# A DLRM top tower with hand-written semaphores: table gathers, PE transposes, grouped pairwise products through a DRAM scratch, and a three-layer MLP over eight 256-sample pairs

A Trainium2 kernel in raw Bass, reviewed for correctness before it was run.

## The reference

~~~python
import numpy as np
import jax
import jax.numpy as jnp
def _softmax(x, axis=-1):
    return jax.nn.softmax(x, axis=axis)
def _gelu(x):
    return jax.nn.gelu(x, approximate=True)
def _silu(x):
    return jax.nn.silu(x)
def _sigmoid(x):
    return jax.nn.sigmoid(x)
def _layernorm(x, axis=-1, eps=1e-05):
    m = jnp.mean(x, axis=axis, keepdims=True)
    v = jnp.var(x, axis=axis, keepdims=True)
    return (x - m) / jnp.sqrt(v + eps)
def _scatter_add(tgt, idx, src, axis=0):
    return tgt.at[idx].add(src)
def _segment_sum(src, seg, n):
    return jax.ops.segment_sum(src, seg, n)
kernel_name = 'mk_dlrm_tower_d1_rec_r8_e66ad3'
def setup_inputs(seed: int=0):
    np.random.seed(seed)
    _w = jnp.asarray
    def _rec_inputs():
        import jax
        import jax.numpy as jnp
        _tk = jax.random.key(seed)
        ids = jnp.stack([jax.random.randint(jax.random.fold_in(_tk, 200 + f), (2048,), 0, v, jnp.int32) for f, v in enumerate([12500, 1250, 1250, 1250, 1000, 1000, 1250, 12500, 12500, 125000, 12500, 1000, 1250, 1000, 12500, 12500, 1000, 1250, 1000, 12500, 1000, 1250, 1000, 1000, 12500, 1250])], axis=1)
        tbl_0 = 0.05 * jax.random.normal(jax.random.fold_in(_tk, 500 + 0), (12500, 128), jnp.float32)
        tbl_1 = 0.05 * jax.random.normal(jax.random.fold_in(_tk, 500 + 1), (1250, 128), jnp.float32)
        tbl_2 = 0.05 * jax.random.normal(jax.random.fold_in(_tk, 500 + 2), (1250, 128), jnp.float32)
        tbl_3 = 0.05 * jax.random.normal(jax.random.fold_in(_tk, 500 + 3), (1250, 128), jnp.float32)
        tbl_4 = 0.05 * jax.random.normal(jax.random.fold_in(_tk, 500 + 4), (1000, 128), jnp.float32)
        tbl_5 = 0.05 * jax.random.normal(jax.random.fold_in(_tk, 500 + 5), (1000, 128), jnp.float32)
        tbl_6 = 0.05 * jax.random.normal(jax.random.fold_in(_tk, 500 + 6), (1250, 128), jnp.float32)
        tbl_7 = 0.05 * jax.random.normal(jax.random.fold_in(_tk, 500 + 7), (12500, 128), jnp.float32)
        tbl_8 = 0.05 * jax.random.normal(jax.random.fold_in(_tk, 500 + 8), (12500, 128), jnp.float32)
        tbl_9 = 0.05 * jax.random.normal(jax.random.fold_in(_tk, 500 + 9), (125000, 128), jnp.float32)
        tbl_10 = 0.05 * jax.random.normal(jax.random.fold_in(_tk, 500 + 10), (12500, 128), jnp.float32)
        tbl_11 = 0.05 * jax.random.normal(jax.random.fold_in(_tk, 500 + 11), (1000, 128), jnp.float32)
        tbl_12 = 0.05 * jax.random.normal(jax.random.fold_in(_tk, 500 + 12), (1250, 128), jnp.float32)
        tbl_13 = 0.05 * jax.random.normal(jax.random.fold_in(_tk, 500 + 13), (1000, 128), jnp.float32)
        tbl_14 = 0.05 * jax.random.normal(jax.random.fold_in(_tk, 500 + 14), (12500, 128), jnp.float32)
        tbl_15 = 0.05 * jax.random.normal(jax.random.fold_in(_tk, 500 + 15), (12500, 128), jnp.float32)
        tbl_16 = 0.05 * jax.random.normal(jax.random.fold_in(_tk, 500 + 16), (1000, 128), jnp.float32)
        tbl_17 = 0.05 * jax.random.normal(jax.random.fold_in(_tk, 500 + 17), (1250, 128), jnp.float32)
        tbl_18 = 0.05 * jax.random.normal(jax.random.fold_in(_tk, 500 + 18), (1000, 128), jnp.float32)
        tbl_19 = 0.05 * jax.random.normal(jax.random.fold_in(_tk, 500 + 19), (12500, 128), jnp.float32)
        tbl_20 = 0.05 * jax.random.normal(jax.random.fold_in(_tk, 500 + 20), (1000, 128), jnp.float32)
        tbl_21 = 0.05 * jax.random.normal(jax.random.fold_in(_tk, 500 + 21), (1250, 128), jnp.float32)
        tbl_22 = 0.05 * jax.random.normal(jax.random.fold_in(_tk, 500 + 22), (1000, 128), jnp.float32)
        tbl_23 = 0.05 * jax.random.normal(jax.random.fold_in(_tk, 500 + 23), (1000, 128), jnp.float32)
        tbl_24 = 0.05 * jax.random.normal(jax.random.fold_in(_tk, 500 + 24), (12500, 128), jnp.float32)
        tbl_25 = 0.05 * jax.random.normal(jax.random.fold_in(_tk, 500 + 25), (1250, 128), jnp.float32)
        _rk = jax.random.fold_in(_tk, 7)
        r_dense_features = -0.000520686 + 1.00062 * jax.random.normal(jax.random.fold_in(_rk, 101), (2048, 128), jnp.float32)
        W_top1 = 0.0405887 * jax.random.normal(jax.random.fold_in(_tk, 801), (607, 512), jnp.float32)
        W_top2 = 0.0441942 * jax.random.normal(jax.random.fold_in(_tk, 802), (512, 256), jnp.float32)
        W_top3 = 0.0625 * jax.random.normal(jax.random.fold_in(_tk, 803), (256, 1), jnp.float32)
        b_top1 = jnp.zeros((512,), jnp.float32)
        b_top2 = jnp.zeros((256,), jnp.float32)
        return (r_dense_features, ids, tbl_0, tbl_1, tbl_2, tbl_3, tbl_4, tbl_5, tbl_6, tbl_7, tbl_8, tbl_9, tbl_10, tbl_11, tbl_12, tbl_13, tbl_14, tbl_15, tbl_16, tbl_17, tbl_18, tbl_19, tbl_20, tbl_21, tbl_22, tbl_23, tbl_24, tbl_25, W_top1, b_top1, W_top2, b_top2, W_top3)
    r_dense_features, ids, tbl_0, tbl_1, tbl_2, tbl_3, tbl_4, tbl_5, tbl_6, tbl_7, tbl_8, tbl_9, tbl_10, tbl_11, tbl_12, tbl_13, tbl_14, tbl_15, tbl_16, tbl_17, tbl_18, tbl_19, tbl_20, tbl_21, tbl_22, tbl_23, tbl_24, tbl_25, W_top1, b_top1, W_top2, b_top2, W_top3 = _rec_inputs()
    def _L0_rec_setup():
        import jax, jax.numpy as jnp
        import numpy as np
        F = 26
        B, D = (2048, 128)
        _IU0, _IU1 = np.triu_indices(F + 1, k=1)
        _IU0 = jnp.asarray(_IU0)
        _IU1 = jnp.asarray(_IU1)
        key = jax.random.key(seed)
        k1, k2 = jax.random.split(key)
        dense_features = jax.random.normal(k1, (B, D), dtype=jnp.float32)
        sparse_features = jax.random.normal(k2, (B, F, D), dtype=jnp.float32)
        return {'dense_features': dense_features, 'sparse_features': sparse_features}
    _L0_rec_all = _L0_rec_setup()
    _L0_rec_in = {k: v for k, v in _L0_rec_all.items() if k in ()}
    del _L0_rec_all
    return {'r_dense_features': r_dense_features, 'ids': ids, 'tbl_0': tbl_0, 'tbl_1': tbl_1, 'tbl_2': tbl_2, 'tbl_3': tbl_3, 'tbl_4': tbl_4, 'tbl_5': tbl_5, 'tbl_6': tbl_6, 'tbl_7': tbl_7, 'tbl_8': tbl_8, 'tbl_9': tbl_9, 'tbl_10': tbl_10, 'tbl_11': tbl_11, 'tbl_12': tbl_12, 'tbl_13': tbl_13, 'tbl_14': tbl_14, 'tbl_15': tbl_15, 'tbl_16': tbl_16, 'tbl_17': tbl_17, 'tbl_18': tbl_18, 'tbl_19': tbl_19, 'tbl_20': tbl_20, 'tbl_21': tbl_21, 'tbl_22': tbl_22, 'tbl_23': tbl_23, 'tbl_24': tbl_24, 'tbl_25': tbl_25, 'W_top1': W_top1, 'b_top1': b_top1, 'W_top2': W_top2, 'b_top2': b_top2, 'W_top3': W_top3}
def reference(r_dense_features, ids, tbl_0, tbl_1, tbl_2, tbl_3, tbl_4, tbl_5, tbl_6, tbl_7, tbl_8, tbl_9, tbl_10, tbl_11, tbl_12, tbl_13, tbl_14, tbl_15, tbl_16, tbl_17, tbl_18, tbl_19, tbl_20, tbl_21, tbl_22, tbl_23, tbl_24, tbl_25, W_top1, b_top1, W_top2, b_top2, W_top3):
    import jax
    import jax.numpy as jnp
    def _L0_rec_ref(dense_features, sparse_features):
        import jax, jax.numpy as jnp
        import numpy as np
        F = 26
        B, D = (2048, 128)
        _IU0, _IU1 = np.triu_indices(F + 1, k=1)
        _IU0 = jnp.asarray(_IU0)
        _IU1 = jnp.asarray(_IU1)
        combined = jnp.concatenate([dense_features[:, None, :], sparse_features], axis=1)
        interactions = jnp.einsum('bfd,bgd->bfg', combined, combined)
        interactions_flat = interactions[:, _IU0, _IU1]
        return jnp.concatenate([dense_features, interactions_flat], axis=1)
    e = jnp.stack([tbl_0[ids[:, 0]], tbl_1[ids[:, 1]], tbl_2[ids[:, 2]], tbl_3[ids[:, 3]], tbl_4[ids[:, 4]], tbl_5[ids[:, 5]], tbl_6[ids[:, 6]], tbl_7[ids[:, 7]], tbl_8[ids[:, 8]], tbl_9[ids[:, 9]], tbl_10[ids[:, 10]], tbl_11[ids[:, 11]], tbl_12[ids[:, 12]], tbl_13[ids[:, 13]], tbl_14[ids[:, 14]], tbl_15[ids[:, 15]], tbl_16[ids[:, 16]], tbl_17[ids[:, 17]], tbl_18[ids[:, 18]], tbl_19[ids[:, 19]], tbl_20[ids[:, 20]], tbl_21[ids[:, 21]], tbl_22[ids[:, 22]], tbl_23[ids[:, 23]], tbl_24[ids[:, 24]], tbl_25[ids[:, 25]]], axis=1)
    z = _L0_rec_ref(r_dense_features, e)
    z = z.reshape(z.shape[0], -1)
    h = jnp.concatenate([z, r_dense_features], axis=1)
    h = jnp.maximum(h @ W_top1 + b_top1, 0.0)
    h = jnp.maximum(h @ W_top2 + b_top2, 0.0)
    y = h @ W_top3
    return y
_drawn_inputs = setup_inputs
def setup_inputs(seed=0):
    import zlib
    import numpy as np
    out = dict(_drawn_inputs(seed))
    spreads = {'b_top1': (0.0, 0.1), 'b_top2': (0.0, 0.1)}
    factors = {}
    for name, (base, spread) in spreads.items():
        noise = np.random.default_rng([zlib.crc32(name.encode()), seed]).standard_normal(out[name].shape)
        drawn = base * np.exp(spread * noise) if base else spread * noise
        out[name] = jnp.asarray(drawn.astype(out[name].dtype))
    for name, factor in factors.items():
        out[name] = (out[name] * factor).astype(out[name].dtype)
    return out
~~~

## The kernel

A first version; none has passed the check yet.

The kernel computes the whole tower in fp32. GpSimd gathers embedding rows, TensorE transposes them, and one matmul per group of four samples forms their 27 by 27 product blocks. The blocks go through the DRAM tensor `square`, from which strided reads pull each of the 351 distinct pairs once, in an order that the host also gives to the rows of `W_top1`. The two dense row blocks of `W_top1` are summed once, and the MLP of pair i-1 runs inside the transposes of pair i, with every engine in its own loop and ordered by monotone semaphores.

~~~python
from contextlib import ExitStack
import concourse.bass as bass
from concourse import mybir
F32 = mybir.dt.float32
I32 = mybir.dt.int32
U32 = mybir.dt.uint32
ALU = mybir.AluOpType
ACT = mybir.ActivationFunctionType
B, D, F = 2048, 128, 26
C = F + 1
T = 128
PAIR = 2 * T
NP = B // PAIR
N1, N2 = 512, 256
QUAD = 4
NQ = -(-F // QUAD)
SLOT = 32
GS = T // 4
GB = 4
NG = GS // GB
MG = 3 * SLOT + C
BLK = 4 * C
HALF = C // 2
RPC = 9
KP = RPC * HALF
NCH = C * HALF // KP
M1, M2 = N1 // 128, N2 // 128
def pair_rows():
    rows = [(C + 1) * p + k for p in range(C - 1) for k in range(1, HALF + 1)]
    return rows + [(C + 1) * p + HALF + 1 for p in range(HALF)]
def program(nc, x_t, ids, tables, w_dense, w_pairs, b1, w2, b2, w3, out):
    ctx = ExitStack()
    with ctx:
        def sb(name, shape, dt=F32):
            return ctx.enter_context(nc.sbuf_tensor(name, shape, dt))
        def ps(name, shape):
            return ctx.enter_context(nc.psum_tensor(name, shape, F32))
        def sem(name):
            return ctx.enter_context(nc.semaphore(name))
        square = nc.dram_tensor("square", (C * C, PAIR), F32, kind="Internal").ap()
        ident = sb("ident", [128, 128])
        index = [sb(f"index{a}", [T, F], I32) for a in range(2)]
        rows = [sb(f"rows{a}", [T, F, D]) for a in range(2)]
        feats = [sb(f"feats{a}", [D, GS, 4, SLOT]) for a in range(2)]
        prods = [sb(f"prods{a}", [MG, BLK, GS]) for a in range(2)]
        pairs = sb("pairs", [KP, NCH, PAIR])
        dense = sb("dense", [D, B])
        h1 = sb("h1", [128, M1, PAIR])
        h2 = sb("h2", [128, M2, PAIR])
        wd = sb("wd", [D, 2, N1])
        wdense = sb("wdense", [D, N1])
        wpairs = sb("wpairs", [KP, NCH, N1])
        w2s = sb("w2s", [128, M1, N2])
        w3s = sb("w3s", [128, M2])
        b1s = sb("b1s", [128, M1])
        b2s = sb("b2s", [128, M2])
        y = sb("y", [1, B])
        p_tr = [ps(f"p_tr{k}", [128, QUAD, T]) for k in range(2)]
        p_gr = [ps(f"p_gr{k}", [128, 512]) for k in range(2)]
        p_mlp = [ps(f"p_mlp{k}", [128, 512]) for k in range(2)]
        s_ident = sem("s_ident")
        s_pad = sem("s_pad")
        s_dense = sem("s_dense")
        s_weights = sem("s_weights")
        s_wdense = sem("s_wdense")
        s_index = [sem(f"s_index{a}") for a in range(2)]
        s_rows = [[sem(f"s_rows{a}_{q}") for q in range(NQ)] for a in range(2)]
        s_turned = sem("s_turned")
        s_feats = sem("s_feats")
        s_fdense = sem("s_fdense")
        s_gram = sem("s_gram")
        s_prods = sem("s_prods")
        s_stored = [sem(f"s_stored{a}") for a in range(2)]
        s_pairs = sem("s_pairs")
        s_h1 = sem("s_h1")
        s_h1r = sem("s_h1r")
        s_h2 = sem("s_h2")
        s_h2r = sem("s_h2r")
        s_y = sem("s_y")
        s_yr = sem("s_yr")
        s_out = sem("s_out")
        s_passed = sem("s_passed")
        def quad(q):
            return range(QUAD * q, min(QUAD * q + QUAD, F))
        block = ctx.enter_context(nc.Block())
        @block.sync
        def _(sp):
            for a in range(2):
                sp.dma_start(index[a][:, :], ids[a * T:a * T + T, :]).then_inc(s_index[a], 16)
            sp.dma_start(dense[:, :], x_t).then_inc(s_dense, 16)
            sp.dma_start(wd[:, :, :], w_dense.rearrange("a d n -> d a n")).then_inc(s_weights, 16)
            sp.dma_start(wpairs[:, :, :], w_pairs.rearrange("c p n -> p c n")).then_inc(s_weights, 16)
            sp.dma_start(w2s[:, :, :], w2.rearrange("(k p) n -> p k n", p=128)).then_inc(s_weights, 16)
            sp.dma_start(w3s[:, :], w3).then_inc(s_weights, 16)
            sp.dma_start(b1s[:, :], b1).then_inc(s_weights, 16)
            sp.dma_start(b2s[:, :], b2).then_inc(s_weights, 16)
            def pair(i, first=False, last=False):
                for a in range(2):
                    if not last:
                        sp.wait_ge(s_turned, (2 * i + a + 1) * NQ)
                        sp.sem_inc(s_passed, 1)
                        sp.dma_start(index[a][:, :], ids[bass.ds((2 * i + 2 + a) * T, T), :])\
                          .then_inc(s_index[a], 16)
                    sp.wait_ge(s_prods, (2 * i + a + 1) * NG)
                    sp.sem_inc(s_passed, 1)
                    if not first and a == 0:
                        sp.wait_ge(s_pairs, 64 * i)
                    for j in range(4):
                        dst = square.rearrange("(f g) s -> f g s", g=C)
                        lo = a * T + j * GS
                        sp.dma_start(dst[:, :, lo:lo + GS],
                                     prods[a][SLOT * j:SLOT * j + C, C * j:C * j + C, :])\
                          .then_inc(s_stored[a], 16)
                for a in range(2):
                    sp.wait_ge(s_stored[a], 64 * i + 64)
                    sp.sem_inc(s_passed, 1)
                if not first:
                    sp.wait_ge(s_h1, M1 * i)
                for c in range(NCH):
                    n = min(RPC, C - 1 - c * RPC)
                    src = bass.AP(square.tensor, ((C + 1) * RPC * c + 1) * PAIR,
                                  [[(C + 1) * PAIR, n], [PAIR, HALF], [1, PAIR]])
                    sp.dma_start(pairs[0:n * HALF, c, :], src).then_inc(s_pairs, 16)
                src = bass.AP(square.tensor, (HALF + 1) * PAIR, [[(C + 1) * PAIR, HALF], [1, PAIR]])
                sp.dma_start(pairs[KP - HALF:KP, NCH - 1, :], src).then_inc(s_pairs, 16)
            pair(0, first=True)
            with sp.Fori(1, NP - 1) as i:
                pair(i)
            pair(NP - 1, last=True)
            sp.wait_ge(s_yr, NP)
            sp.dma_start(out, y[:, :]).then_inc(s_out, 16)
            sp.wait_ge(s_out, 16)
        @block.gpsimd
        def _(pool):
            pool.wait_ge(s_pad, 1)
            pool.affine_select(out=ident[:, :], in_=ident[:, :], compare_op=ALU.not_equal, fill=1.0,
                               base=0, pattern=[[-1, 128]], channel_multiplier=1).then_inc(s_ident, 1)
            def pair(i, first=False):
                for a in range(2):
                    pool.wait_ge(s_index[a], 16 * (i + 1))
                    for q in range(NQ):
                        if not first:
                            pool.wait_ge(s_turned, (2 * i + a - 2) * NQ + q + 1)
                            pool.sem_inc(s_passed, 1)
                        for f in quad(q):
                            pool.indirect_dma_start(
                                out=rows[a][:, f, :], out_offset=None, in_=tables[f],
                                in_offset=bass.IndirectOffsetOnAxis(
                                    ap=index[a][:, f:f + 1].bitcast(U32), axis=0),
                            ).then_inc(s_rows[a][q], 16)
            pair(0, first=True)
            with pool.Fori(1, NP) as i:
                pair(i)
        @block.tensor
        def _(pe):
            pe.wait_ge(s_ident, 1)
            pe.wait_ge(s_pad, 3)
            def turn(i, a, q):
                n = NQ * (2 * i + a) + q
                pe.wait_ge(s_rows[a][q], 16 * len(quad(q)) * (i + 1))
                if not (isinstance(n, int) and n < 2):
                    pe.wait_ge(s_feats, n - 1)
                for k, f in enumerate(quad(q)):
                    mm = pe.transpose(p_tr[(NQ * a + q) % 2][:, k, :], rows[a][:, f, :], ident[:, :])
                mm.then_inc(s_turned, 1)
            def gram(i, a):
                t = 2 * i + a
                pe.wait_ge(s_feats, NQ * (t + 1))
                pe.wait_ge(s_fdense, t + 1)
                for b in range(NG):
                    n = NG * t + b
                    if not (isinstance(n, int) and n < 2):
                        pe.wait_ge(s_prods, n - 1)
                    for k in range(GB):
                        group = feats[a][:, GB * b + k, :, :]
                        mm = pe.matmul(p_gr[b % 2][0:MG, BLK * k:BLK * k + BLK],
                                       group.rearrange("d j f -> d (j f)")[:, 0:MG], group[:, :, 0:C],
                                       start=True, stop=True)
                    mm.then_inc(s_gram, 1)
            def mlp(i, first=False):
                for m in range(M1):
                    if m >= 2:
                        pe.wait_ge(s_h1r, M1 * i + m - 1)
                    elif m == 0 and not first:
                        pe.wait_ge(s_yr, i)
                    cols = slice(128 * m, 128 * m + 128)
                    o = p_mlp[m % 2][:, 0:PAIR]
                    pe.matmul(o, wdense[:, cols], dense[:, bass.ds(i * PAIR, PAIR)], start=True, stop=False)
                    if m == 0:
                        pe.wait_ge(s_pairs, 64 * (i + 1))
                    for c in range(NCH):
                        mm = pe.matmul(o, wpairs[:, c, cols], pairs[:, c, :], start=False,
                                       stop=(c == NCH - 1))
                    mm.then_inc(s_h1, 1)
                pe.wait_ge(s_h1r, M1 * (i + 1))
                for m in range(M2):
                    for k in range(M1):
                        mm = pe.matmul(p_mlp[m % 2][:, 0:PAIR], w2s[:, k, 128 * m:128 * m + 128], h1[:, k, :],
                                       start=(k == 0), stop=(k == M1 - 1))
                    mm.then_inc(s_h2, 1)
                pe.wait_ge(s_h2r, M2 * (i + 1))
                for k in range(M2):
                    mm = pe.matmul(p_mlp[0][0:1, 0:PAIR], w3s[:, k:k + 1], h2[:, k, :], start=(k == 0),
                                   stop=(k == M2 - 1))
                mm.then_inc(s_y, 1)
            def pair(i, first=False, mlp_first=False):
                for q in range(NQ):
                    turn(i, 0, q)
                    if q == 2 and not first:
                        mlp(i - 1, first=mlp_first)
                gram(i, 0)
                for q in range(NQ):
                    turn(i, 1, q)
                gram(i, 1)
            pair(0, first=True)
            pe.wait_ge(s_weights, 96)
            pe.wait_ge(s_wdense, 1)
            pe.wait_ge(s_dense, 16)
            pair(1, mlp_first=True)
            with pe.Fori(2, NP) as i:
                pair(i)
            mlp(NP - 1)
        @block.scalar
        def _(act):
            def keep(i, a, q):
                n = NQ * (2 * i + a) + q
                act.wait_ge(s_turned, n + 1)
                k = len(quad(q))
                dst = feats[a][:, :, :, 1 + QUAD * q:1 + QUAD * q + k].rearrange("d g j f -> d f j g")
                src = p_tr[(NQ * a + q) % 2][:, 0:k, :].rearrange("d f (j g) -> d f j g", j=4)
                nc.scalar.activation(dst, src, ACT.Copy).then_inc(s_feats, 1)
            def keep_dense(i, a):
                src = dense[:, bass.ds((2 * i + a) * T, T)].rearrange("d (j g) -> d j g", j=4)
                nc.scalar.activation(feats[a][:, :, :, 0].rearrange("d g j -> d j g"), src,
                                     ACT.Copy).then_inc(s_fdense, 1)
            def mlp(i):
                for m in range(M1):
                    act.wait_ge(s_h1, M1 * i + m + 1)
                    nc.scalar.activation(h1[:, m, :], p_mlp[m % 2][:, 0:PAIR], ACT.Relu,
                                         bias=b1s[:, m:m + 1]).then_inc(s_h1r, 1)
                for m in range(M2):
                    act.wait_ge(s_h2, M2 * i + m + 1)
                    nc.scalar.activation(h2[:, m, :], p_mlp[m % 2][:, 0:PAIR], ACT.Relu,
                                         bias=b2s[:, m:m + 1]).then_inc(s_h2r, 1)
                act.wait_ge(s_y, i + 1)
                nc.scalar.activation(y[:, bass.ds(i * PAIR, PAIR)], p_mlp[0][0:1, 0:PAIR], ACT.Copy).then_inc(s_yr, 1)
            def pair(i, first=False):
                for a in range(2):
                    if not first:
                        act.wait_ge(s_gram, NG * (2 * i + a - 1))
                    keep_dense(i, a)
                    for q in range(NQ):
                        keep(i, a, q)
                        if a == 0 and q == 2 and not first:
                            mlp(i - 1)
            act.wait_ge(s_dense, 16)
            pair(0, first=True)
            act.wait_ge(s_weights, 96)
            with act.Fori(1, NP) as i:
                pair(i)
            mlp(NP - 1)
        @block.vector
        def _(dve):
            nc.vector.memset(ident[:, :], 0.0).then_inc(s_pad, 1)
            for a in range(2):
                nc.vector.memset(feats[a][:, :, :, C:], 0.0).then_inc(s_pad, 1)
            dve.wait_ge(s_weights, 96)
            nc.vector.tensor_tensor(wdense[:, :], wd[:, 0, :], wd[:, 1, :], ALU.add).then_inc(s_wdense, 1)
            def pair(i, first=False):
                for a in range(2):
                    t = 2 * i + a
                    if not first:
                        dve.wait_ge(s_stored[a], 64 * i)
                    for b in range(NG):
                        dve.wait_ge(s_gram, NG * t + b + 1)
                        src = p_gr[b % 2][0:MG, 0:GB * BLK].rearrange("p (g c) -> p c g", g=GB)
                        nc.vector.tensor_copy(prods[a][:, :, GB * b:GB * b + GB], src).then_inc(s_prods, 1)
            pair(0, first=True)
            with dve.Fori(1, NP) as i:
                pair(i)
def kernel(**inputs):
    import numpy as np
    import concourse.bacc as bacc
    from concourse.bass_utils import run_bass_kernel_spmd
    w1 = np.asarray(inputs["W_top1"])
    f, g = np.triu_indices(C, k=1)
    row_of = {(int(p), int(q)): D + n for n, (p, q) in enumerate(zip(f, g))}
    order = [row_of[tuple(sorted(divmod(r, C)))] for r in pair_rows()]
    arrays = {
        "in_x_t": np.ascontiguousarray(np.asarray(inputs["r_dense_features"]).T),
        "in_ids": np.ascontiguousarray(inputs["ids"]),
        "in_w_dense": np.ascontiguousarray(np.stack([w1[0:D], w1[D + len(f):]])),
        "in_w_pairs": np.ascontiguousarray(w1[order].reshape(NCH, KP, N1)),
        "in_b1": np.ascontiguousarray(np.asarray(inputs["b_top1"]).reshape(M1, 128).T),
        "in_w2": np.ascontiguousarray(inputs["W_top2"]),
        "in_b2": np.ascontiguousarray(np.asarray(inputs["b_top2"]).reshape(M2, 128).T),
        "in_w3": np.ascontiguousarray(np.asarray(inputs["W_top3"]).reshape(M2, 128).T),
    }
    for n in range(F):
        arrays[f"in_table_{n}"] = np.ascontiguousarray(inputs[f"tbl_{n}"])
    nc = bacc.Bacc("TRN2", target_bir_lowering=False, num_devices=1)
    ap = {k: nc.dram_tensor(k, a.shape, mybir.dt.from_np(a.dtype), kind="ExternalInput").ap()
          for k, a in arrays.items()}
    out = nc.dram_tensor("out_y", (B, 1), F32, kind="ExternalOutput").ap()
    program(nc, ap["in_x_t"], ap["in_ids"], [ap[f"in_table_{n}"] for n in range(F)], ap["in_w_dense"],
            ap["in_w_pairs"], ap["in_b1"], ap["in_w2"], ap["in_b2"], ap["in_w3"],
            out.rearrange("s a -> a s"))
    r = run_bass_kernel_spmd(nc, [arrays], core_ids=[0])
    return r.results[0]["out_y"]
~~~

## The check

The check is the build for the chip, then a run in the instruction-level simulator with its race detector on. The run must end, and the outputs must be finite and agree with the reference within bounds. The ways it can end:

A. it passes
B. a data race: two accesses to the same memory (SBUF, PSUM or DRAM) that nothing orders, a PSUM bank conflict among them
C. a semaphore race: a wait that different increments can meet, or an increment or clear that is not ordered with a wait and can change what the wait sees
D. deadlock or hang: instructions wait on each other for ever, whether the build finds the cycle, the simulator stops, or the run times out
E. NaN or inf turns up in an output or on the way
F. wrong values: finite, but they differ from the reference by more than the check allows
G. a read of memory that was never written or still holds another tile's data, or an access out of bounds
H. the build refuses the kernel: no space, an operand or instruction that the hardware rules do not allow, or a check of the builder such as low-precision accumulation
I. the chip stops the program with an error

## The review, before the run

**Pair selection (numerics).** Row `(C + 1) * p + k` of `square` is (p, p+k) when p+k < 27, and otherwise (p+1, p+k-27).
- The first form covers differences 1 to 13 and the second covers 15 to 26. The tail `(C + 1) * p + HALF + 1` covers 14.
- That is 338 + 13 = 351 rows, each pair once. The host sorts each pair before its lookup, so weights match.
- Chunks hold 9, 9 and 8 row groups, or 117, 117 and 104 partitions. The tail fills partitions 104 to 116.
- The highest source row is 713 of 729.
- Dense rows 0:128 and 479:607 are added into `wdense`, as the reference requires.

**Gather and index.** Each `s_rows[a][q]` gets 16 per gather, and PE waits for `16 * len(quad(q)) * (i + 1)`, the full count.
- The next gathers into those rows wait on `s_turned` for the same quad, so no later increment can meet that wait.
- `index[a]` is reloaded only after `(2 * i + a + 1) * NQ` turns, when every gather that reads it has landed.

**p_tr, two banks.** n = 7(2i+a)+q has the parity of `(NQ * a + q) % 2`. Turn n waits for `s_feats` >= n-1, so keep n-2 is done. Safe.

**feats.** `keep_dense` waits for `NG * (2 * i + a - 1)`, which means gram t-2 has finished with this buffer. Slots 27 to 31 are zeroed, and PE waits for `s_pad` >= 3. ScalarE's first slot-0 write is not ordered with that memset, but the bytes are disjoint.

**p_gr and prods.**
- Four 108-column outputs take 432 of 512 columns. Each is a complete start/stop group, so a later start clears only written-bits and not data (the Trainium skill, "PSUM — Partial Sum Buffer").
- PE waits for `s_prods` >= n-1, which protects the bank.
- DVE waits for `s_stored[a]` >= 64i before it rewrites `prods[a]`. Four stores of 16 give exactly that.

**square and pairs.**
- Stores of pair i wait for `s_pairs` >= 64i, so the old reads have landed.
- Fetches wait for both `s_stored` counts at 64i+64, and for `s_h1` >= 4i before overwriting `pairs`.
- PE waits for 64(i+1). The next fetches need a later `s_h1`, so the count is unambiguous.

**p_mlp, h1, h2, y.** m=2 and m=3 wait for the ReLU of m-2. Layer 2 waits for all four ReLUs, layer 3 for both `s_h2r`, and the next pair's m=0 for `s_yr`. h1 and h2 are rewritten only after later PE increments. `y` leaves after `s_yr` reaches 8.

**Deadlock.** PE and ScalarE both place `mlp(i-1)` after quad 2 of a=0. The indices for pair i are requested in sync's pair i-1, before its `s_h1` wait. Trip counts agree: sync 1+6+1, PE 2+6, the rest 1+7. No cycle found.

**Weights.** Six loads give 96, and every consumer waits for 96 before its first use.

**Space.** SBUF takes about 130 KB per partition and PSUM six of eight banks. All samples and rows of `square`, `pairs`, `prods` and `y` are written before they are read.

**Least trust: the DMA edges on sync and GpSimd.**
- The fetch `pairs[0:n * HALF, c, :]` is [117, 256], while its source is [9, 13, 256]. Element counts and order agree, and the destination takes its partitions from dim 0 alone. A builder that insists on equal shapes would refuse it. The matmul with output [123, 108] and moving operand [128, 4, 27] raises the same question.
- `s_passed` follows most waits but not the `s_index` wait in front of pair 0's gathers, nor `s_pairs` or `s_h1`. If a wait bound only the next DMA, the later gathers would be unordered with the index load. The sequencer runs in order, so this should hold. The `s_pairs` and `s_h1` waits are also implied by `s_prods`, because the gram comes after `mlp(i-1)` on PE.

Chances: A 59%, B 11%, C 4%, D 3%, E 1%, F 3%, G 3%, H 15%, I 1%.
Forecast: A.

## The result

The version passed the check.

## Why

The check ended in a pass with the race detector on. No earlier try and no run with a part left out is shown. The orders below are therefore read from the code and agree with the result. Every broken variant named here was not run.

**DRAM scratch `square`.** Sync stores pair i only after `sp.wait_ge(s_pairs, 64 * i)`, so the four fetches of each earlier pair have landed. It fetches only after `sp.wait_ge(s_stored[a], 64 * i + 64)` for both a, which is four stores of 16 for each half. Waiting for the a=0 half only would let a fetch read sample columns of the a=1 half still being written.

**`pairs`.** The refill waits for `sp.wait_ge(s_h1, M1 * i)`, so all four layer-1 groups of the pair before have read it. PE waits for `64 * (i + 1)`, which counts three chunks and the tail. Leaving the tail out of the count would let PE read partitions 104 to 116 of the last chunk too early.

**`p_tr`.** The bank is `(NQ * a + q) % 2` and PE waits for `s_feats` at n - 1. NQ is 7, an odd number. With plain `q % 2`, quad 6 of one half and quad 0 of the next would share bank 0 as neighbours, while the turn's own wait covers only n - 2; the `s_feats` wait of the gram between them, at `NQ * (t + 1)`, would cover quad 6. The 14 quads of a pair keep the parity across trips.

**`p_gr` and `prods`.** NG is 8, so `b % 2` matches the parity of n, and `s_prods` at n - 1 frees the bank. DVE rewrites `prods[a]` only after `dve.wait_ge(s_stored[a], 64 * i)`.

**`p_mlp`.** There are two banks for three layers. The wait `M1 * i + m - 1` frees the bank for m = 2 and m = 3. Layers 2 and 3 wait for all earlier ReLUs, and the next pair waits for `s_yr`. Group m = 1 has no wait of its own. It needs none, because PE's wait for `s_h2r` before layer 3 of the pair before already covers the last ReLU that read bank 1.

**Order of the programs.** PE and ScalarE both run `mlp(i - 1)` after quad 2 of a = 0. If PE ran it after quad 0, PE would wait in it for `s_h1r`. ScalarE would still be waiting for quad 1, which PE turns only later. That would be a hang.

**Index loads.** The sync loop runs to trip 6, whose last slice starts at (12 + 2 + 1) * 128 = 1920 and ends at 2048. The final pair has `last=True` and loads no index. Without that flag it would ask for rows from 2048 on.

**Values.** The 26 row groups of 13 and the tail of 13 give 351 distinct pairs. Both the fetches and the weight rows take their order from this rule. The zeroed slots 27 to 31 reach only rows of `prods` that no store takes.

**Builder questions.** The pass shows that a [117, 256] destination with a [9, 13, 256] source was accepted. It also shows that a [123, 108] matmul output with a [128, 4, 27] moving operand was accepted.

**Not settled.** Nothing waits on `s_passed`, and the pass does not show whether its increments are needed. The gathers of pair 0 follow their `s_index` wait without such an increment and passed. The DMAs behind the `s_pairs`, `s_h1` and `s_yr` waits on sync also have none. The waits that such an increment does follow were not run without it. The error margin of the result is not shown either.

## On a chip

A simulator pass leaves open the run time and how the chip's fp32 sums round over the long contractions; nothing shown decides either. The scratch ordering should carry over, because the Trainium skill ("DMA: Bandwidth & Descriptors") says that the full semaphore count means the data has landed, and the code waits for full counts.

## The review in hindsight

The forecast was right. The deciding step was pairing each reused buffer with a wait and its count: four stores against 64i, four fetches against 64(i+1), and the bank parity of n for `p_tr`. The matching place of `mlp(i-1)` in the PE and ScalarE programs closed the hang.

The two doubts under "least trust" were fair to raise. The largest share beside A, 15% for H, rested on whether the builder wants equal operand shapes. The printed code could not settle that; the run did. The remark that the `s_pairs` and `s_h1` waits are implied by `s_prods` is correct, since the gram of pair i follows `mlp(i-1)` on PE.

One real gap is that the bounds of the `ids` slices under the loop variable were never worked out. The review only says "Trip counts agree: sync 1+6+1". The largest slice ends at 2048, so the gap did no harm. The `p_mlp` line also gives no reason why m = 1 may start without a wait.

## What to carry to other kernels

When hand-written semaphores guard rotating buffers, write down for each buffer the increments per trip and the wait value, and check that the bank formula keeps its parity across inner and outer loops. Where two engines interleave the same stages, check that each stage stands at the same place in both programs. For data passed through DRAM, wait for the full count of every store before the read and of every read before the next store; the Trainium skill ("DMA: Bandwidth & Descriptors") says that sharing a queue does not order them.
